# A change to a kernel

A Trainium2 kernel in Tile for eight cores. Each change is traced through the code before it is run; then its result is given, and at the end why.

## The reference

~~~python
import numpy as np
import jax
import jax.numpy as jnp
def _softmax(x, axis=-1):
    return jax.nn.softmax(x, axis=axis)
def _gelu(x):
    return jax.nn.gelu(x, approximate=True)
def _silu(x):
    return jax.nn.silu(x)
def _sigmoid(x):
    return jax.nn.sigmoid(x)
def _layernorm(x, axis=-1, eps=1e-5):
    m = jnp.mean(x, axis=axis, keepdims=True)
    v = jnp.var(x, axis=axis, keepdims=True)
    return (x - m) / jnp.sqrt(v + eps)
def _scatter_add(tgt, idx, src, axis=0):
    return tgt.at[idx].add(src)
def _segment_sum(src, seg, n):
    return jax.ops.segment_sum(src, seg, n)
kernel_name = 'mk_adj_preln_d2_adj_512_5e125e'
def setup_float32(seed: int = 0):
    np.random.seed(seed)
    _w = jnp.asarray
    def _rec_inputs():
        import jax
        import jax.numpy as jnp
        _gk = jax.random.key(0)
        x = 7.22e-05 + 1 * jax.random.normal(jax.random.fold_in(_gk, 1), (128, 128, 512), jnp.float32)
        _w = (1.0 + jnp.arange(128, dtype=jnp.float32)) ** -0.5
        _w = _w / _w.mean()
        _pij = jnp.clip(0.125 * _w[:, None] * _w[None, :], 0.0, 1.0)
        _a = jax.random.uniform(jax.random.fold_in(_gk, 2), (128, 128, 128)) < _pij
        _a = jnp.logical_or(_a, jnp.swapaxes(_a, -1, -2))
        _a = jnp.logical_or(_a, jnp.eye(128, dtype=bool))
        _af = _a.astype(jnp.float32)
        _af = _af * jax.random.uniform(jax.random.fold_in(_gk, 3), (128, 128, 128), jnp.float32, 0.05, 1)
        adj = _af
        return x, adj
    x, adj = _rec_inputs()
    def _L0_gnn_setup():
        import jax, jax.numpy as jnp
        import numpy as np
        EPS_LN = 1e-05
        def hypergraph_conv(x, adj, W, b):
            N, C, _ = adj.shape
            H = (adj != 0).astype(x.dtype)
            w = adj.reshape(N, -1)[:, :C]
            xw = jnp.einsum('ncd,hd->nch', x, W)
            Dn = jnp.einsum('nce,ne->nc', H, w)
            Dn = jnp.where(Dn > 0, 1.0 / Dn, 0.0)
            Be = H.sum(axis=1)
            Be = jnp.where(Be > 0, 1.0 / Be, 0.0)
            m = Be[:, :, None] * jnp.einsum('nce,nch->neh', H, xw)
            out = Dn[:, :, None] * jnp.einsum('nce,neh->nch', H, m)
            return out + b
        def layer_norm(x, g, b):
            mu = jnp.mean(x, axis=-1, keepdims=True)
            var = jnp.var(x, axis=-1, keepdims=True)
            return (x - mu) * jax.lax.rsqrt(var + EPS_LN) * g + b
        key = jax.random.key(0)
        ks = jax.random.split(key, 4)
        N, C, Din, Dh, Dout = (16, 1024, 512, 1024, 512)
        x = jax.random.normal(ks[0], (N, C, Din), dtype=jnp.float32)
        adj = jax.random.uniform(ks[1], (N, C, C), dtype=jnp.float32, minval=0.1, maxval=1.0)
        W1 = jax.random.normal(ks[2], (Dh, Din), dtype=jnp.float32) * (1.0 / np.sqrt(Din))
        b1 = jnp.zeros((Dh,), dtype=jnp.float32)
        gamma = jnp.ones((Dh,), dtype=jnp.float32)
        beta = jnp.zeros((Dh,), dtype=jnp.float32)
        W2 = jax.random.normal(ks[3], (Dout, Dh), dtype=jnp.float32) * (1.0 / np.sqrt(Dh))
        b2 = jnp.zeros((Dout,), dtype=jnp.float32)
        return {'x': x, 'adj': adj, 'W1': W1, 'b1': b1, 'gamma': gamma, 'beta': beta, 'W2': W2, 'b2': b2}
    _L0_gnn_all = _L0_gnn_setup()
    _L0_gnn_in = {k: v for k, v in _L0_gnn_all.items() if k in ('W1', 'b1', 'gamma', 'beta', 'W2', 'b2', )}
    del _L0_gnn_all
    def _L1_gnn_setup():
        import jax, jax.numpy as jnp
        import numpy as np
        EPS = 1e-06
        key = jax.random.key(0)
        k1, k2, k3 = jax.random.split(key, 3)
        B, N, F, O = (8, 4096, 512, 512)
        x = jax.random.normal(k1, (B, N, F), dtype=jnp.float32)
        adj = jax.random.uniform(k2, (B, N, N), dtype=jnp.float32)
        W = jax.random.normal(k3, (O, 2 * F), dtype=jnp.float32) * (1.0 / np.sqrt(2 * F))
        return {'x': x, 'adj': adj, 'W': W}
    _L1_gnn_all = _L1_gnn_setup()
    _L1_gnn_in = {k: v for k, v in _L1_gnn_all.items() if k in ('W', )}
    del _L1_gnn_all
    return {
        "x": x,
        "adj": adj,
        "L0_gnn_W1": _L0_gnn_in["W1"],
        "L0_gnn_b1": _L0_gnn_in["b1"],
        "L0_gnn_gamma": _L0_gnn_in["gamma"],
        "L0_gnn_beta": _L0_gnn_in["beta"],
        "L0_gnn_W2": _L0_gnn_in["W2"],
        "L0_gnn_b2": _L0_gnn_in["b2"],
        "L1_gnn_W": _L1_gnn_in["W"],
    }
def reference_float32(x, adj, L0_gnn_W1, L0_gnn_b1, L0_gnn_gamma, L0_gnn_beta, L0_gnn_W2, L0_gnn_b2, L1_gnn_W):
    import jax
    import jax.numpy as jnp
    def _L0_gnn_ref(x, adj, W1, b1, gamma, beta, W2, b2):
        import jax, jax.numpy as jnp
        import numpy as np
        EPS_LN = 1e-05
        def hypergraph_conv(x, adj, W, b):
            N, C, _ = adj.shape
            H = (adj != 0).astype(x.dtype)
            w = adj.reshape(N, -1)[:, :C]
            xw = jnp.einsum('ncd,hd->nch', x, W)
            Dn = jnp.einsum('nce,ne->nc', H, w)
            Dn = jnp.where(Dn > 0, 1.0 / Dn, 0.0)
            Be = H.sum(axis=1)
            Be = jnp.where(Be > 0, 1.0 / Be, 0.0)
            m = Be[:, :, None] * jnp.einsum('nce,nch->neh', H, xw)
            out = Dn[:, :, None] * jnp.einsum('nce,neh->nch', H, m)
            return out + b
        def layer_norm(x, g, b):
            mu = jnp.mean(x, axis=-1, keepdims=True)
            var = jnp.var(x, axis=-1, keepdims=True)
            return (x - mu) * jax.lax.rsqrt(var + EPS_LN) * g + b
        h = jax.nn.relu(hypergraph_conv(x, adj, W1, b1))
        h = layer_norm(h, gamma, beta)
        y = hypergraph_conv(h, adj, W2, b2)
        return y + x
    def _L1_gnn_ref(x, adj, W):
        import jax, jax.numpy as jnp
        import numpy as np
        EPS = 1e-06
        deg = jnp.sum(adj, axis=-1, keepdims=True)
        agg = jnp.einsum('bij,bjf->bif', adj, x) / jnp.maximum(deg, EPS)
        cat = jnp.concatenate([x, agg], axis=2)
        out = jnp.einsum('bnf,of->bno', cat, W)
        return jax.nn.relu(out)
    h = jnp.maximum(_layernorm(x, axis=-1), 0.0)
    x = x + _L0_gnn_ref(h, adj, L0_gnn_W1, L0_gnn_b1, L0_gnn_gamma, L0_gnn_beta, L0_gnn_W2, L0_gnn_b2)
    h = jnp.maximum(_layernorm(x, axis=-1), 0.0)
    x = x + _L1_gnn_ref(h, adj, L1_gnn_W)
    return x
def setup_inputs():
    return {k: jnp.asarray(v).astype(jnp.bfloat16) for k, v in setup_float32(0).items()}
def reference(**inputs):
    out = reference_float32(**{k: v.astype(jnp.float32) for k, v in inputs.items()})
    return jax.tree.map(lambda v: v.astype(jnp.bfloat16), out)
~~~

## The kernel

This version passes the check below.

~~~python
from contextlib import ExitStack
import concourse.bass as bass
from concourse import mybir
from concourse.libnrt import get_dma_mask_from_physical, logical_to_physical_core_id
from concourse.masks import make_identity
BF = mybir.dt.bfloat16
F32 = mybir.dt.float32
ALU = mybir.AluOpType
ACTF = mybir.ActivationFunctionType
AX = mybir.AxisListType
ENG = mybir.EngineType
P = 128
NB = 16
NP = NB // 2
D = 512
DH = 1024
KD = D // P
KH = DH // P
NARMS = 256
ND = 13
def input_shard_spec():
    return {
        "x": (("core_a", "core_b", "hbm"), None, None),
        "adj": (("core_a", "core_b", "hbm"), None, None),
    }
def kernel(tc, ins, outs):
    with ExitStack() as es:
        _kernel(tc, ins, outs, es)
def _kernel(tc, ins, outs, es):
    nc = tc.nc
    x, adj = ins["x"], ins["adj"]
    W1, b1 = ins["L0_gnn_W1"], ins["L0_gnn_b1"]
    gamma, beta = ins["L0_gnn_gamma"], ins["L0_gnn_beta"]
    W2, b2, W = ins["L0_gnn_W2"], ins["L0_gnn_b2"], ins["L1_gnn_W"]
    out = outs[0]
    def pool(name, bufs, space=None):
        kw = {} if space is None else {"space": space}
        return es.enter_context(tc.tile_pool(name=name, bufs=bufs, **kw))
    PS = bass.MemoryType.PSUM
    const = pool("const", 1)
    landp = pool("land", 1)
    dramp = pool("landd", 1, bass.MemoryType.DRAM)
    sp_ = pool("setup", 1)
    gp = pool("gp", 3)
    bp = pool("bp", 4)
    sm = pool("small", 4)
    pab = pool("pab", 2, PS)
    pc = pool("pc", 1, PS)
    pst = pool("pst", 1, PS)
    pye = pool("pye", 2, PS)
    pd = pool("pd", 2, PS)
    land_s = landp.tile([P, NB - ND, 7, D], BF, name="land_s")
    land_d = dramp.tile([ND, 7, P, D], BF, name="land_d")
    bw2_d = dramp.tile([KD, P], F32, name="bw2_d")
    chunks = [(0, 2), (2, 2), (4, 4), (8, 8)]
    chunk_of = {b: ci for ci, (s, n) in enumerate(chunks) for b in range(s, s + n)}
    xs, adjs, wbs = [], [], []
    for ci, (s, n) in enumerate(chunks):
        xs.append(sp_.tile([P, n, D], BF, name=f"x{ci}"))
        adjs.append(sp_.tile([P, n, P], BF, name=f"adj{ci}"))
        wbs.append(sp_.tile([P, n, P], BF, name=f"wb{ci}"))
    def load_adj(ci, eng):
        s, n = chunks[ci]
        eng.dma_start(out=adjs[ci][:], in_=adj[s:s + n, :, :].rearrange("n c e -> c n e"))
    def load_wb(ci, eng):
        s, n = chunks[ci]
        eng.dma_start(out=wbs[ci][:], in_=adj[s:s + n, 0, :].partition_broadcast(P))
    def load_x(ci, eng):
        s, n = chunks[ci]
        eng.dma_start(out=xs[ci][:], in_=x[s:s + n, :, :].rearrange("n c d -> c n d"))
    w1t = const.tile([P, KD, DH], BF, name="w1t")
    w2t = const.tile([P, KH, D], BF, name="w2t")
    wt = const.tile([P, KH, D], BF, name="wt")
    vec = const.tile([24, P], BF, name="vec")
    b2b = const.tile([P, D], BF, name="b2b")
    load_adj(0, nc.sync)
    load_wb(0, nc.scalar)
    load_x(0, nc.sync)
    nc.sync.dma_start_transpose(out=w1t[:], in_=W1[:, :])
    nc.gpsimd.dma_start(out=vec[0:8, :], in_=b1[:].rearrange("(k p) -> k p", p=P))
    nc.gpsimd.dma_start(out=vec[8:16, :], in_=gamma[:].rearrange("(k p) -> k p", p=P))
    nc.gpsimd.dma_start(out=vec[16:24, :], in_=beta[:].rearrange("(k p) -> k p", p=P))
    load_adj(1, nc.sync)
    load_wb(1, nc.sync)
    load_x(1, nc.sync)
    nc.sync.dma_start_transpose(out=w2t[:], in_=W2[:, :])
    load_adj(2, nc.sync)
    load_wb(2, nc.sync)
    load_x(2, nc.sync)
    nc.sync.dma_start(out=b2b[:], in_=b2[:].partition_broadcast(P))
    load_adj(3, nc.sync)
    load_wb(3, nc.sync)
    ident = const.tile([P, P], BF, name="ident")
    make_identity(nc, ident[:])
    eps = const.tile([P, 1], F32, name="eps")
    nc.vector.memset(eps[:], 1e-5)
    ones = const.tile([P, P], BF, name="ones")
    nc.vector.memset(ones[:], 1.0)
    warm = const.tile([P, 1], F32, name="warm")
    nc.scalar.activation(warm[:], eps[:], ACTF.Sqrt)
    vcol = const.tile([P, 24], F32, name="vcol")
    gcol = const.tile([P, KH], BF, name="gcol")
    bcol = const.tile([P, KH], BF, name="bcol")
    gb = const.tile([P, KH, P], BF, name="gb")
    w2c = const.tile([P, KH, D], BF, name="w2c")
    wmean = const.tile([P, D], F32, name="wmean")
    bw2c = const.tile([P, KD], F32, name="bw2c")
    bw2 = const.tile([P, D], F32, name="bw2")
    def prep_vec():
        vps = pd.tile([P, 24], BF, tag="d", name="vps")
        nc.tensor.transpose(vps[:], vec[:], ident[0:24, 0:24])
        nc.vector.tensor_copy(vcol[:], vps[:])
        nc.vector.tensor_scalar(out=gcol[:], in0=vcol[:, 8:16], scalar1=1.0 / DH, scalar2=None, op0=ALU.mult)
        nc.vector.tensor_copy(bcol[:], vcol[:, 16:24])
        nc.vector.tensor_copy(gb[:], gcol[:].unsqueeze(2).to_broadcast([P, KH, P]))
    def prep_w2():
        mps = pc.tile([P, D], F32, tag="c", name="mps")
        for k in range(KH):
            nc.tensor.matmul(mps[:], lhsT=gb[:, k, :], rhs=w2t[:, k, :], start=(k == 0), stop=(k == KH - 1))
        nc.scalar.copy(wmean[:], mps[:])
        bps = pst.tile([P, KD], F32, tag="s", name="bps")
        for o in range(KD):
            for k in range(KH):
                nc.tensor.matmul(bps[:, o:o + 1], lhsT=w2t[:, k, o * P:(o + 1) * P], rhs=bcol[:, k:k + 1],
                                 start=(k == 0), stop=(k == KH - 1))
        nc.scalar.copy(bw2c[:], bps[:])
        nc.sync.dma_start(out=bw2_d[:, :].rearrange("o p -> p o"), in_=bw2c[:])
        nc.sync.dma_start(out=bw2[:], in_=bw2_d[:, :].rearrange("o p -> (o p)").partition_broadcast(P))
        for k in range(KH):
            if k > 4:
                w2g = gp.tile([P, D], BF, tag="w2g", name="w2g", bufs=2)
                nc.scalar.activation(w2g[:], w2t[:, k, :], ACTF.Copy, scale=vcol[:, 8 + k:9 + k])
                nc.gpsimd.tensor_tensor(out=w2c[:, k, :], in0=w2g[:], in1=wmean[:], op=ALU.subtract)
                continue
            nc.vector.scalar_tensor_tensor(out=w2c[:, k, :], in0=w2t[:, k, :], scalar=vcol[:, 8 + k:9 + k], in1=wmean[:],
                                           op0=ALU.mult, op1=ALU.subtract)
    st = {}
    def setup_h(ci):
        s, n = chunks[ci]
        at, wb = adjs[ci], wbs[ci]
        T = lambda nm: sp_.tile([P, n, P], BF, name=f"{nm}{ci}")
        H, HT, HDT = T("H"), T("HT"), T("HDT")
        nc.vector.tensor_scalar(out=H[:], in0=at[:], scalar1=0.0, scalar2=None, op0=ALU.not_equal)
        (nc.gpsimd if ci == 3 else nc.vector).tensor_tensor(out=wb[:], in0=H[:], in1=wb[:], op=ALU.mult)
        if ci < 2:
            hps = pd.tile([P, n, P], BF, tag="d", name="hps")
            for b in range(n):
                nc.tensor.transpose(hps[:, b, :], H[:, b, :], ident[:])
            nc.scalar.copy(HT[:], hps[:])
        else:
            nc.sync.dma_start_transpose(out=HT[:], in_=H[:].rearrange("p n e -> p (n e)"))
        dn = sp_.tile([P, n], F32, name=f"dn{ci}")
        nc.vector.tensor_reduce(out=dn[:], in_=wb[:], axis=AX.X, op=ALU.add)
        dpos = sp_.tile([P, n], F32, name=f"dpos{ci}")
        nc.vector.tensor_scalar(out=dpos[:], in0=dn[:], scalar1=0.0, scalar2=None, op0=ALU.is_gt)
        nc.vector.tensor_scalar(out=dn[:], in0=dn[:], scalar1=1e-30, scalar2=None, op0=ALU.max)
        nc.vector.reciprocal(dn[:], dn[:])
        nc.vector.tensor_tensor(out=dn[:], in0=dn[:], in1=dpos[:], op=ALU.mult)
        if ci < 3:
            for b in range(n):
                nc.vector.tensor_scalar(out=wb[:, b, :], in0=H[:, b, :], scalar1=dn[:, b:b + 1], scalar2=None, op0=ALU.mult)
        else:
            nc.gpsimd.tensor_tensor(out=wb[:], in0=H[:], in1=dn[:].unsqueeze(2).to_broadcast([P, n, P]), op=ALU.mult)
        st["h", ci] = H
        st["c", ci] = (HT, HDT)
    def setup_be(ci):
        s, n = chunks[ci]
        H = st["h", ci]
        bps = pst.tile([P, n], F32, tag="s", name="beps")
        for b in range(n):
            nc.tensor.matmul(bps[:, b:b + 1], lhsT=H[:, b, :], rhs=ones[:, 0:1], start=True, stop=True)
        be = sp_.tile([P, n], F32, name=f"be{ci}")
        bpos = sp_.tile([P, n], F32, name=f"bpos{ci}")
        nc.vector.tensor_scalar(out=bpos[:], in0=bps[:], scalar1=0.0, scalar2=None, op0=ALU.is_gt)
        nc.vector.tensor_scalar(out=be[:], in0=bps[:], scalar1=1.0, scalar2=None, op0=ALU.max)
        nc.vector.reciprocal(be[:], be[:])
        nc.vector.tensor_tensor(out=be[:], in0=be[:], in1=bpos[:], op=ALU.mult)
        st["be", ci] = be
    def setup_hd(ci):
        s, n = chunks[ci]
        HT, HDT = st["c", ci]
        wb, be = wbs[ci], st["be", ci]
        if ci < 2:
            dps = pd.tile([P, n, P], BF, tag="d", name="hdps")
            for b in range(n):
                nc.tensor.transpose(dps[:, b, :], wb[:, b, :], ident[:])
            src = dps
        else:
            nc.sync.dma_start_transpose(out=HDT[:], in_=wb[:].rearrange("p n e -> p (n e)"))
            src = HDT
        if ci < 3:
            for b in range(n):
                nc.vector.tensor_scalar(out=HDT[:, b, :], in0=src[:, b, :], scalar1=be[:, b:b + 1], scalar2=None, op0=ALU.mult)
        else:
            nc.gpsimd.tensor_tensor(out=HDT[:], in0=HDT[:], in1=be[:].unsqueeze(2).to_broadcast([P, n, P]), op=ALU.mult)
    def setup_an(ci):
        s, n = chunks[ci]
        at = adjs[ci]
        dg = sp_.tile([P, n], F32, name=f"dg{ci}")
        nc.vector.tensor_reduce(out=dg[:], in_=at[:], axis=AX.X, op=ALU.add)
        nc.vector.tensor_scalar(out=dg[:], in0=dg[:], scalar1=1e-6, scalar2=None, op0=ALU.max)
        nc.vector.reciprocal(dg[:], dg[:])
        if ci < 2:
            for b in range(n):
                nc.vector.tensor_scalar(out=at[:, b, :], in0=at[:, b, :], scalar1=dg[:, b:b + 1], scalar2=None, op0=ALU.mult)
        else:
            nc.gpsimd.tensor_tensor(out=at[:], in0=at[:], in1=dg[:].unsqueeze(2).to_broadcast([P, n, P]), op=ALU.mult)
        anT = sp_.tile([P, n, P], BF, name=f"anT{ci}")
        if ci < 2:
            nps = pd.tile([P, n, P], BF, tag="d", name="nps")
            for b in range(n):
                nc.tensor.transpose(nps[:, b, :], at[:, b, :], ident[:])
            nc.scalar.copy(anT[:], nps[:])
        else:
            nc.sync.dma_start_transpose(out=anT[:], in_=at[:].rearrange("p n e -> p (n e)"))
        st["an", ci] = anT
    def ln_small(mv, n, tag):
        sd = sm.tile([P, n], F32, tag=f"sd{tag}", name="sd")
        nc.scalar.activation(sd[:], mv[:, :, 1], ACTF.Sqrt, bias=eps[:])
        rs = sm.tile([P, n], F32, tag=f"rs{tag}", name="rs")
        nc.vector.reciprocal(rs[:], sd[:])
        nm = sm.tile([P, n], F32, tag=f"nm{tag}", name="nm")
        nc.vector.scalar_tensor_tensor(out=nm[:], in0=mv[:, :, 0], scalar=-1.0, in1=rs[:], op0=ALU.mult, op1=ALU.mult)
        return rs, nm
    def ln1(p):
        ci = chunk_of[2 * p]
        o = 2 * p - chunks[ci][0]
        xt = xs[ci]
        mv = sm.tile([P, 2, 2], F32, tag="mv1", name="mv1")
        for b in range(2):
            bs = sm.tile([P, 6], F32, tag="bs1", name="bs1")
            nc.vector.bn_stats(out=bs[:], in_=xt[:, o + b, :])
            nc.vector.bn_aggr(out=mv[:, b, :], in_=bs[:])
        rs, nm = ln_small(mv, 2, "a")
        h = gp.tile([P, 2, D], BF, tag="h", name="h", bufs=5)
        for b in range(2):
            nc.scalar.activation(h[:, b, :], xt[:, o + b, :], ACTF.Relu, bias=nm[:, b:b + 1], scale=rs[:, b:b + 1])
        st["h", p, 0] = h
    def resid(p):
        ci = chunk_of[2 * p]
        o = 2 * p - chunks[ci][0]
        xt, h = xs[ci], st["h", p, 0]
        t = gp.tile([P, 2, D], BF, tag="t", name="t", bufs=3)
        for b in range(2):
            nc.gpsimd.tensor_tensor(out=t[:, b, :], in0=xt[:, o + b, :], in1=b2b[:], op=ALU.add)
            nc.gpsimd.tensor_tensor(out=t[:, b, :], in0=t[:, b, :], in1=h[:, b, :], op=ALU.add)
        st["t", p] = t
    def stage_g(p):
        ci = chunk_of[2 * p]
        o = 2 * p - chunks[ci][0]
        HT, HDT = st["c", ci]
        aps = pst.tile([P, 2, P], F32, tag="s", name="aps")
        for b in range(2):
            nc.tensor.matmul(aps[:, b, :], lhsT=HT[:, o + b, :], rhs=HDT[:, o + b, :], start=True, stop=True)
        AT = gp.tile([P, 2, P], BF, tag="AT", name="AT", bufs=5)
        nc.scalar.copy(AT[:], aps[:])
        st["AT", p] = AT
    def stage_a(p):
        h, AT = st["h", p, 0], st["AT", p]
        aht = gp.tile([P, KD, 2 * P], BF, tag="aht", name="aht")
        for k2 in range(KD // 2):
            ps = pd.tile([P, 2, 2, P], F32, tag="d", name="psa")
            for kk in range(2):
                k = 2 * k2 + kk
                for b in range(2):
                    nc.tensor.matmul(ps[:, kk, b, :], lhsT=h[:, b, k * P:(k + 1) * P], rhs=AT[:, b, :], start=True, stop=True)
            (nc.scalar.copy if k2 else nc.vector.tensor_copy)(aht[:, 2 * k2:2 * k2 + 2, :], ps[:].rearrange("p k b c -> p k (b c)"))
        st["aht", p] = aht
    def stage_b(p, half):
        aht = st["aht", p]
        if half == 0:
            st["r", p] = gp.tile([P, 2, KH, 2 * P], BF, tag="r", name="r")
        r = st["r", p]
        for m2 in range(half * KH // 4, (half + 1) * KH // 4):
            ps = pab.tile([P, 2, 2 * P], F32, tag="ab", name="psb")
            for mm in range(2):
                m = 2 * m2 + mm
                for k in range(KD):
                    nc.tensor.matmul(ps[:, mm, :], lhsT=w1t[:, k, m * P:(m + 1) * P], rhs=aht[:, k, :], start=(k == 0), stop=(k == KD - 1))
            for mm in range(2):
                m = 2 * m2 + mm
                nc.scalar.activation(r[:, 0, m, :], ps[:, mm, :], ACTF.Relu, bias=vcol[:, m:m + 1])
    def tree(p, half):
        r = st["r", p]
        s0, s1, s2 = half * 4, half * 4 + 2, half * 4 + 4
        nc.vector.tensor_tensor(out=r[:, 1, s0:s2, :], in0=r[:, 0, s0:s2, :], in1=r[:, 0, s0:s2, :], op=ALU.mult)
        t2 = gp.tile([P, 2, 2, 2 * P], BF, tag="t2", name="t2", bufs=2)
        nc.vector.tensor_tensor(out=t2[:], in0=r[:, :, s0:s1, :], in1=r[:, :, s1:s2, :], op=ALU.add)
        th = gp.tile([P, 2, 2 * P], BF, tag=f"th{half}", name="th", bufs=2)
        nc.vector.tensor_tensor(out=th[:], in0=t2[:, :, 0, :], in1=t2[:, :, 1, :], op=ALU.add)
        st["th", p, half] = th
        if half == 1:
            t1 = gp.tile([P, 2, 2 * P], BF, tag="t1", name="t1", bufs=2)
            (nc.gpsimd if p else nc.vector).tensor_tensor(out=t1[:], in0=st["th", p, 0][:], in1=th[:], op=ALU.add)
            st["t1", p] = t1
    def stats(p):
        t1 = st["t1", p]
        sps = pst.tile([P, 2, 2], F32, tag="s", name="sps")
        for j in range(2):
            for b in range(2):
                nc.tensor.matmul(sps[:, j, b:b + 1], lhsT=t1[:, j, b * P:(b + 1) * P], rhs=ones[:, 0:1], start=True, stop=True)
        m = sm.tile([P, 2, 2], F32, tag="m", name="m")
        nc.vector.tensor_scalar(out=m[:], in0=sps[:], scalar1=1.0 / DH, scalar2=None, op0=ALU.mult)
        v = sm.tile([P, 2], F32, tag="v", name="v")
        nc.vector.tensor_tensor(out=v[:], in0=m[:, 0, :], in1=m[:, 0, :], op=ALU.mult)
        nc.vector.tensor_tensor(out=v[:], in0=m[:, 1, :], in1=v[:], op=ALU.subtract)
        nc.vector.tensor_scalar(out=v[:], in0=v[:], scalar1=0.0, scalar2=None, op0=ALU.max)
        sd = sm.tile([P, 2], F32, tag="sdc", name="sdc")
        nc.scalar.activation(sd[:], v[:], ACTF.Sqrt, bias=eps[:])
        rs = sm.tile([P, 2], F32, tag="rsc", name="rsc")
        nc.vector.reciprocal(rs[:], sd[:])
        st["rs", p] = rs
    def stage_c(i):
        p, b = divmod(i, 2)
        r = st["r", p]
        cps = pc.tile([P, D], F32, tag="c", name="cps")
        for k in range(KH):
            nc.tensor.matmul(cps[:], lhsT=r[:, 0, k, b * P:(b + 1) * P], rhs=w2c[:, k, :], start=(k == 0), stop=(k == KH - 1))
        rs = st["rs", p]
        xw = bp.tile([P, D], BF, tag="xw", name="xw")
        nc.vector.scalar_tensor_tensor(out=xw[:], in0=cps[:], scalar=rs[:, b:b + 1], in1=bw2[:], op0=ALU.mult, op1=ALU.add)
        st["xw", i] = xw
    def stage_y(i):
        p, b = divmod(i, 2)
        AT, t, xw = st["AT", p], st["t", p], st["xw", i]
        yps = pye.tile([P, D], F32, tag="ye", name="yps")
        nc.tensor.matmul(yps[:], lhsT=AT[:, b, :], rhs=xw[:], start=True, stop=True)
        x1 = bp.tile([P, D], F32, tag="x1", name="x1")
        nc.vector.tensor_tensor(out=x1[:], in0=yps[:], in1=t[:, b, :], op=ALU.add)
        bs = sm.tile([P, 6], F32, tag="bs2", name="bs2")
        nc.vector.bn_stats(out=bs[:], in_=x1[:])
        mv = sm.tile([P, 1, 2], F32, tag="mv2", name="mv2")
        nc.vector.bn_aggr(out=mv[:, 0, :], in_=bs[:])
        rs, nm = ln_small(mv, 1, "b")
        h2 = bp.tile([P, D], BF, tag="h2", name="h2")
        nc.scalar.activation(h2[:], x1[:], ACTF.Relu, bias=nm[:], scale=rs[:])
        st["x1", i], st["h2", i] = x1, h2
    def stage_d(i):
        ci = chunk_of[i]
        o = i - chunks[ci][0]
        anT = st["an", ci]
        h2 = st["h2", i]
        cat = bp.tile([P, KD, 2, P], BF, tag="cat", name="cat")
        for k2 in range(KD // 2):
            dps = pd.tile([P, 2, 2, P], F32, tag="d", name="dps")
            for kk in range(2):
                k = 2 * k2 + kk
                nc.tensor.matmul(dps[:, kk, 0, :], lhsT=h2[:, k * P:(k + 1) * P], rhs=ident[:], start=True, stop=True)
                nc.tensor.matmul(dps[:, kk, 1, :], lhsT=h2[:, k * P:(k + 1) * P], rhs=anT[:, o, :], start=True, stop=True)
            nc.scalar.copy(cat[:, 2 * k2:2 * k2 + 2, :, :], dps[:])
        st["cat", i] = cat
    def stage_e(i):
        cat, x1 = st["cat", i], st["x1", i]
        late = i >= NB - 2
        ops = (pab if late else pye).tile([P, D], F32, tag="ab" if late else "ye", name="ops")
        j = 0
        for k in range(KD):
            for half in range(2):
                nc.tensor.matmul(ops[:], lhsT=cat[:, k, half, :], rhs=wt[:, half * KD + k, :], start=(j == 0), stop=(j == KH - 1))
                j += 1
        ob = bp.tile([P, D], BF, tag="ob", name="ob", bufs=10)
        nc.vector.scalar_tensor_tensor(out=ob[:], in0=ops[:], scalar=0.0, in1=x1[:], op0=ALU.max, op1=ALU.add)
        send(i, ob, coll["cc"])
    out_r = out[:, :, :].rearrange("(r n) c d -> n r c d", r=8)
    def send(n, ob, cc):
        for arm in tc.SwitchCoreId([ENG.Pool, ENG.SP], n=NARMS):
            lg = arm.logical
            rank = lg % 8
            phys = lambda r: logical_to_physical_core_id(lg - rank + r, arm.node_id_4, trn_type="TRN2")
            root = phys(0)
            if rank == 0:
                if n == 0:
                    cc.wait_entry_barrier(synchronizes=[])
                total = sum(bin(get_dma_mask_from_physical(phys(r), root)).count("1") for r in range(1, 8))
                nc.sync.dma_start(out=out[n, :, :], in_=ob[:])
                if n < ND:
                    src, dst = land_d[n, :, :, :], out_r[n, 1:8, :, :]
                else:
                    src, dst = land_s[:, n - ND, :, :], out_r[n, 1:8, :, :].rearrange("r c d -> c r d")
                cc.wait_inc(cc.sems[n], total, acquire=[src])
                nc.sync.dma_start(out=dst, in_=src)
            else:
                dst = land_d[n, rank - 1, :, :] if n < ND else land_s[:, n - ND, rank - 1, :]
                cc.remote_dma(dst, ob[:], remote_sem=cc.sems[n], pid=root % 8, routing_id=arm.pa.rid,
                              dma_engine_mask=get_dma_mask_from_physical(phys(rank), root))
    coll = {}
    def open_cc():
        coll["cc"] = es.enter_context(tc.collective(replica_groups=[list(range(8))], shared_outs=[land_d[:], land_s[:]], sems=NB))
    with tc.manual_schedule(engines={ENG.PE}):
        setup_h(0)
        setup_be(0)
        setup_hd(0)
        ln1(0)
        stage_g(0)
        prep_vec()
        stage_a(0)
        stage_b(0, 0)
        setup_h(1)
        setup_be(1)
        stage_b(0, 1)
        setup_hd(1)
        ln1(1)
        prep_w2()
        stage_g(1)
        stage_a(1)
        resid(0)
        tree(0, 0)
        tree(0, 1)
        stage_b(1, 0)
        stats(0)
        setup_h(2)
        setup_be(2)
        setup_hd(2)
        nc.sync.dma_start_transpose(out=wt[:], in_=W[:, :])
        load_x(3, nc.sync)
        ln1(2)
        stage_b(1, 1)
        for i in range(NB):
            p, b = divmod(i, 2)
            q = p + 2
            if i == 0:
                stage_g(2)
                stage_c(0)
                stage_a(2)
            else:
                if b == 0 and q < NP:
                    stage_a(q)
                stage_c(i)
            if b == 1 and p + 1 < NP:
                stats(p + 1)
            if i >= 2:
                stage_e(i - 2)
            elif q < NP:
                stage_b(q, b)
            if b == 1 and q + 1 < NP:
                stage_g(q + 1)
            stage_y(i)
            if i == 0:
                setup_an(0)
                tree(1, 0)
                tree(1, 1)
            elif i == 1:
                tree(2, 0)
                tree(2, 1)
                setup_an(1)
            elif b == 1 and q < NP:
                tree(q, 0)
            elif b == 0 and p > 1 and q - 1 < NP:
                tree(q - 1, 1)
            if i >= 1:
                stage_d(i - 1)
            if i >= 2 and q < NP:
                stage_b(q, b)
            if b == 0 and q + 1 < NP:
                ln1(q + 1)
            if b == 0 and p + 1 < NP:
                resid(p + 1)
            if i == 0:
                setup_h(3)
                setup_an(2)
            if i == 1:
                setup_be(3)
                setup_hd(3)
                setup_an(3)
                open_cc()
        stage_e(NB - 2)
        stage_d(NB - 1)
        stage_e(NB - 1)
~~~

## The check

Each version is built for the chip and then run in the instruction-level simulator with its race detector on. The run must end, and the outputs must be finite and agree with the reference within bounds. A version can fail by a data race, a semaphore race, a deadlock, NaN or inf, wrong values, a read of memory that it has not written, or a refusal by the build. The simulator fills memory that was never written with NaN and refuses most reads of bytes that still belong to an earlier tile. Tile gives a tile its slot at its first write; tiles of one tag take their slots in the order in which the code first writes them, while other ready work may be reordered; a deadlock over slots is found when the kernel is built.

## Change 1, to the kernel above

~~~diff
--- before.py
+++ after.py
@@ -51,7 +51,6 @@
     pd = pool("pd", 2, PS)
     land_s = landp.tile([P, NB - ND, 7, D], BF, name="land_s")
     land_d = dramp.tile([ND, 7, P, D], BF, name="land_d")
-    bw2_d = dramp.tile([KD, P], F32, name="bw2_d")
     chunks = [(0, 2), (2, 2), (4, 4), (8, 8)]
     chunk_of = {b: ci for ci, (s, n) in enumerate(chunks) for b in range(s, s + n)}
     xs, adjs, wbs = [], [], []
@@ -73,75 +72,79 @@
     wt = const.tile([P, KH, D], BF, name="wt")
     vec = const.tile([24, P], BF, name="vec")
     b2b = const.tile([P, D], BF, name="b2b")
-    load_adj(0, nc.sync)
-    load_wb(0, nc.scalar)
-    load_x(0, nc.sync)
-    nc.sync.dma_start_transpose(out=w1t[:], in_=W1[:, :])
-    nc.gpsimd.dma_start(out=vec[0:8, :], in_=b1[:].rearrange("(k p) -> k p", p=P))
-    nc.gpsimd.dma_start(out=vec[8:16, :], in_=gamma[:].rearrange("(k p) -> k p", p=P))
-    nc.gpsimd.dma_start(out=vec[16:24, :], in_=beta[:].rearrange("(k p) -> k p", p=P))
-    load_adj(1, nc.sync)
-    load_wb(1, nc.sync)
-    load_x(1, nc.sync)
-    nc.sync.dma_start_transpose(out=w2t[:], in_=W2[:, :])
-    load_adj(2, nc.sync)
-    load_wb(2, nc.sync)
-    load_x(2, nc.sync)
-    nc.sync.dma_start(out=b2b[:], in_=b2[:].partition_broadcast(P))
-    load_adj(3, nc.sync)
-    load_wb(3, nc.sync)
     ident = const.tile([P, P], BF, name="ident")
-    make_identity(nc, ident[:])
     eps = const.tile([P, 1], F32, name="eps")
-    nc.vector.memset(eps[:], 1e-5)
     ones = const.tile([P, P], BF, name="ones")
-    nc.vector.memset(ones[:], 1.0)
     warm = const.tile([P, 1], F32, name="warm")
-    nc.scalar.activation(warm[:], eps[:], ACTF.Sqrt)
+    def begin():
+        load_adj(0, nc.sync)
+        load_wb(0, nc.scalar)
+        load_x(0, nc.sync)
+        nc.sync.dma_start(out=vec[0:8, :], in_=b1[:].rearrange("(k p) -> k p", p=P))
+        nc.scalar.dma_start(out=vec[8:16, :], in_=gamma[:].rearrange("(k p) -> k p", p=P))
+        nc.sync.dma_start_transpose(out=w1t[:], in_=W1[:, :])
+        make_identity(nc, ident[:])
+        nc.gpsimd.dma_start(out=vec[16:24, :], in_=beta[:].rearrange("(k p) -> k p", p=P))
+        load_adj(1, nc.sync)
+        load_wb(1, nc.sync)
+        load_x(1, nc.sync)
+        nc.sync.dma_start(out=b2b[:], in_=b2[:].partition_broadcast(P))
+        nc.sync.dma_start_transpose(out=w2t[:], in_=W2[:, :])
+        load_adj(2, nc.sync)
+        load_wb(2, nc.sync)
+        load_x(2, nc.sync)
+        nc.vector.memset(eps[:], 1e-5)
+        nc.vector.memset(ones[:], 1.0)
+        nc.scalar.activation(warm[:], eps[:], ACTF.Sqrt)
     vcol = const.tile([P, 24], F32, name="vcol")
-    gcol = const.tile([P, KH], BF, name="gcol")
-    bcol = const.tile([P, KH], BF, name="bcol")
-    gb = const.tile([P, KH, P], BF, name="gb")
+    gbcol = const.tile([P, KH, 2], BF, name="gbcol")
+    wdiag = const.tile([P, 2, KD, P], BF, name="wdiag")
     w2c = const.tile([P, KH, D], BF, name="w2c")
     wmean = const.tile([P, D], F32, name="wmean")
-    bw2c = const.tile([P, KD], F32, name="bw2c")
+    wsum = const.tile([P, 2, KD], F32, name="wsum")
     bw2 = const.tile([P, D], F32, name="bw2")
     def prep_vec():
         vps = pd.tile([P, 24], BF, tag="d", name="vps")
         nc.tensor.transpose(vps[:], vec[:], ident[0:24, 0:24])
         nc.vector.tensor_copy(vcol[:], vps[:])
-        nc.vector.tensor_scalar(out=gcol[:], in0=vcol[:, 8:16], scalar1=1.0 / DH, scalar2=None, op0=ALU.mult)
-        nc.vector.tensor_copy(bcol[:], vcol[:, 16:24])
-        nc.vector.tensor_copy(gb[:], gcol[:].unsqueeze(2).to_broadcast([P, KH, P]))
-    def prep_w2():
-        mps = pc.tile([P, D], F32, tag="c", name="mps")
-        for k in range(KH):
-            nc.tensor.matmul(mps[:], lhsT=gb[:, k, :], rhs=w2t[:, k, :], start=(k == 0), stop=(k == KH - 1))
-        nc.scalar.copy(wmean[:], mps[:])
-        bps = pst.tile([P, KD], F32, tag="s", name="bps")
+        nc.vector.tensor_scalar(out=gbcol[:, :, 0], in0=vcol[:, 8:16], scalar1=1.0 / DH, scalar2=None, op0=ALU.mult)
+        nc.vector.tensor_copy(gbcol[:, :, 1], vcol[:, 16:24])
+    def prep_sums():
+        bps = pst.tile([P, KD, 2], F32, tag="s", name="bps")
         for o in range(KD):
             for k in range(KH):
-                nc.tensor.matmul(bps[:, o:o + 1], lhsT=w2t[:, k, o * P:(o + 1) * P], rhs=bcol[:, k:k + 1],
+                nc.tensor.matmul(bps[:, o, :], lhsT=w2t[:, k, o * P:(o + 1) * P], rhs=gbcol[:, k, :],
                                  start=(k == 0), stop=(k == KH - 1))
-        nc.scalar.copy(bw2c[:], bps[:])
-        nc.sync.dma_start(out=bw2_d[:, :].rearrange("o p -> p o"), in_=bw2c[:])
-        nc.sync.dma_start(out=bw2[:], in_=bw2_d[:, :].rearrange("o p -> (o p)").partition_broadcast(P))
-        for k in range(KH):
-            if k > 4:
-                w2g = gp.tile([P, D], BF, tag="w2g", name="w2g", bufs=2)
-                nc.scalar.activation(w2g[:], w2t[:, k, :], ACTF.Copy, scale=vcol[:, 8 + k:9 + k])
-                nc.gpsimd.tensor_tensor(out=w2c[:, k, :], in0=w2g[:], in1=wmean[:], op=ALU.subtract)
-                continue
-            nc.vector.scalar_tensor_tensor(out=w2c[:, k, :], in0=w2t[:, k, :], scalar=vcol[:, 8 + k:9 + k], in1=wmean[:],
-                                           op0=ALU.mult, op1=ALU.subtract)
+        nc.vector.tensor_copy(wsum[:], bps[:].rearrange("p o j -> p j o"))
+        for j in range(2):
+            for o in range(KD):
+                nc.vector.tensor_scalar(out=wdiag[:, j, o, :], in0=ident[:], scalar1=wsum[:, j, o:o + 1], scalar2=None, op0=ALU.mult)
+    def prep_rows():
+        mps = pc.tile([P, D], F32, tag="c", name="mps")
+        nc.tensor.matmul(mps[:], lhsT=ones[:], rhs=wdiag[:, 0, :, :], start=True, stop=True)
+        b2ps = pye.tile([P, D], F32, tag="ye", name="b2ps")
+        nc.tensor.matmul(b2ps[:], lhsT=ones[:], rhs=wdiag[:, 1, :, :], start=True, stop=True)
+        nc.scalar.copy(wmean[:], mps[:])
+        nc.scalar.copy(bw2[:], b2ps[:])
+    w2gs = {}
+    def prep_w2g(ks):
+        for k in ks:
+            w2g = gp.tile([P, D], BF, tag="w2g", name="w2g", bufs=3)
+            nc.scalar.activation(w2g[:], w2t[:, k, :], ACTF.Copy, scale=vcol[:, 8 + k:9 + k])
+            w2gs[k] = w2g
+    def prep_w2c(ks):
+        for k in ks:
+            if k in w2gs:
+                nc.gpsimd.tensor_tensor(out=w2c[:, k, :], in0=w2gs[k][:], in1=wmean[:], op=ALU.subtract)
+            else:
+                nc.vector.scalar_tensor_tensor(out=w2c[:, k, :], in0=w2t[:, k, :], scalar=vcol[:, 8 + k:9 + k], in1=wmean[:],
+                                               op0=ALU.mult, op1=ALU.subtract)
     st = {}
     def setup_h(ci):
         s, n = chunks[ci]
-        at, wb = adjs[ci], wbs[ci]
         T = lambda nm: sp_.tile([P, n, P], BF, name=f"{nm}{ci}")
         H, HT, HDT = T("H"), T("HT"), T("HDT")
-        nc.vector.tensor_scalar(out=H[:], in0=at[:], scalar1=0.0, scalar2=None, op0=ALU.not_equal)
-        (nc.gpsimd if ci == 3 else nc.vector).tensor_tensor(out=wb[:], in0=H[:], in1=wb[:], op=ALU.mult)
+        nc.vector.tensor_scalar(out=H[:], in0=adjs[ci][:], scalar1=0.0, scalar2=None, op0=ALU.not_equal)
         if ci < 2:
             hps = pd.tile([P, n, P], BF, tag="d", name="hps")
             for b in range(n):
@@ -149,20 +152,23 @@
             nc.scalar.copy(HT[:], hps[:])
         else:
             nc.sync.dma_start_transpose(out=HT[:], in_=H[:].rearrange("p n e -> p (n e)"))
+        st["h", ci] = H
+        st["c", ci] = (HT, HDT)
+    def setup_dn(ci):
+        s, n = chunks[ci]
+        wb, H = wbs[ci], st["h", ci]
+        (nc.gpsimd if ci == 3 else nc.vector).tensor_tensor(out=wb[:], in0=H[:], in1=wb[:], op=ALU.mult)
         dn = sp_.tile([P, n], F32, name=f"dn{ci}")
         nc.vector.tensor_reduce(out=dn[:], in_=wb[:], axis=AX.X, op=ALU.add)
-        dpos = sp_.tile([P, n], F32, name=f"dpos{ci}")
-        nc.vector.tensor_scalar(out=dpos[:], in0=dn[:], scalar1=0.0, scalar2=None, op0=ALU.is_gt)
-        nc.vector.tensor_scalar(out=dn[:], in0=dn[:], scalar1=1e-30, scalar2=None, op0=ALU.max)
-        nc.vector.reciprocal(dn[:], dn[:])
-        nc.vector.tensor_tensor(out=dn[:], in0=dn[:], in1=dpos[:], op=ALU.mult)
+        dr = sp_.tile([P, n], F32, name=f"dr{ci}")
+        nc.vector.tensor_scalar(out=dr[:], in0=dn[:], scalar1=1e-30, scalar2=None, op0=ALU.max)
+        nc.vector.reciprocal(dr[:], dr[:])
+        nc.vector.scalar_tensor_tensor(out=dn[:], in0=dn[:], scalar=0.0, in1=dr[:], op0=ALU.is_gt, op1=ALU.mult)
         if ci < 3:
             for b in range(n):
                 nc.vector.tensor_scalar(out=wb[:, b, :], in0=H[:, b, :], scalar1=dn[:, b:b + 1], scalar2=None, op0=ALU.mult)
         else:
             nc.gpsimd.tensor_tensor(out=wb[:], in0=H[:], in1=dn[:].unsqueeze(2).to_broadcast([P, n, P]), op=ALU.mult)
-        st["h", ci] = H
-        st["c", ci] = (HT, HDT)
     def setup_be(ci):
         s, n = chunks[ci]
         H = st["h", ci]
@@ -170,11 +176,8 @@
         for b in range(n):
             nc.tensor.matmul(bps[:, b:b + 1], lhsT=H[:, b, :], rhs=ones[:, 0:1], start=True, stop=True)
         be = sp_.tile([P, n], F32, name=f"be{ci}")
-        bpos = sp_.tile([P, n], F32, name=f"bpos{ci}")
-        nc.vector.tensor_scalar(out=bpos[:], in0=bps[:], scalar1=0.0, scalar2=None, op0=ALU.is_gt)
         nc.vector.tensor_scalar(out=be[:], in0=bps[:], scalar1=1.0, scalar2=None, op0=ALU.max)
         nc.vector.reciprocal(be[:], be[:])
-        nc.vector.tensor_tensor(out=be[:], in0=be[:], in1=bpos[:], op=ALU.mult)
         st["be", ci] = be
     def setup_hd(ci):
         s, n = chunks[ci]
@@ -222,7 +225,7 @@
         nm = sm.tile([P, n], F32, tag=f"nm{tag}", name="nm")
         nc.vector.scalar_tensor_tensor(out=nm[:], in0=mv[:, :, 0], scalar=-1.0, in1=rs[:], op0=ALU.mult, op1=ALU.mult)
         return rs, nm
-    def ln1(p):
+    def ln1_stats(p):
         ci = chunk_of[2 * p]
         o = 2 * p - chunks[ci][0]
         xt = xs[ci]
@@ -231,11 +234,24 @@
             bs = sm.tile([P, 6], F32, tag="bs1", name="bs1")
             nc.vector.bn_stats(out=bs[:], in_=xt[:, o + b, :])
             nc.vector.bn_aggr(out=mv[:, b, :], in_=bs[:])
-        rs, nm = ln_small(mv, 2, "a")
+        st["mv", p] = mv
+    def ln1_h(p, both=False):
+        ci = chunk_of[2 * p]
+        o = 2 * p - chunks[ci][0]
+        xt = xs[ci]
+        rs, nm = ln_small(st["mv", p], 2, "a")
         h = gp.tile([P, 2, D], BF, tag="h", name="h", bufs=5)
         for b in range(2):
-            nc.scalar.activation(h[:, b, :], xt[:, o + b, :], ACTF.Relu, bias=nm[:, b:b + 1], scale=rs[:, b:b + 1])
+            if b and both:
+                nc.vector.tensor_scalar(out=h[:, b, :], in0=xt[:, o + b, :], scalar1=rs[:, b:b + 1], scalar2=nm[:, b:b + 1],
+                                        op0=ALU.mult, op1=ALU.add)
+                nc.vector.tensor_scalar(out=h[:, b, :], in0=h[:, b, :], scalar1=0.0, scalar2=None, op0=ALU.max)
+            else:
+                nc.scalar.activation(h[:, b, :], xt[:, o + b, :], ACTF.Relu, bias=nm[:, b:b + 1], scale=rs[:, b:b + 1])
         st["h", p, 0] = h
+    def ln1(p):
+        ln1_stats(p)
+        ln1_h(p)
     def resid(p):
         ci = chunk_of[2 * p]
         o = 2 * p - chunks[ci][0]
@@ -291,14 +307,20 @@
         st["th", p, half] = th
         if half == 1:
             t1 = gp.tile([P, 2, 2 * P], BF, tag="t1", name="t1", bufs=2)
-            (nc.gpsimd if p else nc.vector).tensor_tensor(out=t1[:], in0=st["th", p, 0][:], in1=th[:], op=ALU.add)
+            nc.gpsimd.tensor_tensor(out=t1[:], in0=st["th", p, 0][:], in1=th[:], op=ALU.add)
             st["t1", p] = t1
+    def square(p, half):
+        r = st["r", p]
+        nc.gpsimd.tensor_tensor(out=r[:, 1, half * 4:half * 4 + 4, :], in0=r[:, 0, half * 4:half * 4 + 4, :],
+                                in1=r[:, 0, half * 4:half * 4 + 4, :], op=ALU.mult)
     def stats(p):
-        t1 = st["t1", p]
         sps = pst.tile([P, 2, 2], F32, tag="s", name="sps")
+        r, t1 = st["r", p], st.get(("t1", p))
         for j in range(2):
             for b in range(2):
-                nc.tensor.matmul(sps[:, j, b:b + 1], lhsT=t1[:, j, b * P:(b + 1) * P], rhs=ones[:, 0:1], start=True, stop=True)
+                for k in range(KH if t1 is None else 1):
+                    lhsT = r[:, j, k, b * P:(b + 1) * P] if t1 is None else t1[:, j, b * P:(b + 1) * P]
+                    nc.tensor.matmul(sps[:, j, b:b + 1], lhsT=lhsT, rhs=ones[:, 0:1], start=(k == 0), stop=(t1 is not None or k == KH - 1))
         m = sm.tile([P, 2, 2], F32, tag="m", name="m")
         nc.vector.tensor_scalar(out=m[:], in0=sps[:], scalar1=1.0 / DH, scalar2=None, op0=ALU.mult)
         v = sm.tile([P, 2], F32, tag="v", name="v")
@@ -331,10 +353,13 @@
         nc.vector.bn_stats(out=bs[:], in_=x1[:])
         mv = sm.tile([P, 1, 2], F32, tag="mv2", name="mv2")
         nc.vector.bn_aggr(out=mv[:, 0, :], in_=bs[:])
-        rs, nm = ln_small(mv, 1, "b")
+        st["x1", i], st["mv2", i] = x1, mv
+    def stage_h2(i):
+        x1 = st["x1", i]
+        rs, nm = ln_small(st["mv2", i], 1, "b")
         h2 = bp.tile([P, D], BF, tag="h2", name="h2")
         nc.scalar.activation(h2[:], x1[:], ACTF.Relu, bias=nm[:], scale=rs[:])
-        st["x1", i], st["h2", i] = x1, h2
+        st["h2", i] = h2
     def stage_d(i):
         ci = chunk_of[i]
         o = i - chunks[ci][0]
@@ -387,82 +412,100 @@
     def open_cc():
         coll["cc"] = es.enter_context(tc.collective(replica_groups=[list(range(8))], shared_outs=[land_d[:], land_s[:]], sems=NB))
     with tc.manual_schedule(engines={ENG.PE}):
-        setup_h(0)
-        setup_be(0)
-        setup_hd(0)
-        ln1(0)
-        stage_g(0)
-        prep_vec()
-        stage_a(0)
-        stage_b(0, 0)
-        setup_h(1)
-        setup_be(1)
-        stage_b(0, 1)
-        setup_hd(1)
-        ln1(1)
-        prep_w2()
-        stage_g(1)
-        stage_a(1)
-        resid(0)
-        tree(0, 0)
-        tree(0, 1)
-        stage_b(1, 0)
-        stats(0)
-        setup_h(2)
-        setup_be(2)
-        setup_hd(2)
-        nc.sync.dma_start_transpose(out=wt[:], in_=W[:, :])
-        load_x(3, nc.sync)
-        ln1(2)
-        stage_b(1, 1)
-        for i in range(NB):
+        with tc.manual_schedule(engines={ENG.DVE, ENG.Activation, ENG.Pool, ENG.SP}):
+            begin()
+            setup_h(0)
+            setup_dn(0)
+            setup_be(0)
+            ln1_stats(0)
+            setup_hd(0)
+            ln1_h(0, both=True)
+            stage_g(0)
+            prep_vec()
+            stage_a(0)
+            resid(0)
+            stage_b(0, 0)
+            square(0, 0)
+            setup_h(1)
+            setup_dn(1)
+            setup_be(1)
+            ln1_stats(1)
+            stage_b(0, 1)
+            square(0, 1)
+            setup_hd(1)
+            ln1_h(1, both=True)
+            stage_g(1)
+            setup_h(2)
+            setup_dn(2)
+            prep_sums()
+            prep_w2g([5, 6, 7])
+            prep_rows()
+            stage_a(1)
+            prep_w2c([5, 6, 7])
+            setup_be(2)
+            setup_hd(2)
+            load_adj(3, nc.sync)
+            load_wb(3, nc.sync)
+            load_x(3, nc.sync)
+            nc.sync.dma_start_transpose(out=wt[:], in_=W[:, :])
+            stage_b(1, 0)
+            prep_w2c([0, 1, 2, 3, 4])
+            ln1(2)
+            stage_b(1, 1)
+            resid(1)
+            stats(0)
+            stage_g(2)
+            stage_c(0)
+            stage_a(2)
+            tree(1, 0)
+            stage_b(2, 0)
+            stage_y(0)
+            stage_h2(0)
+            tree(1, 1)
+            setup_an(0)
+            stage_c(1)
+            stats(1)
+            ln1_stats(3)
+            stage_b(2, 1)
+            stage_g(3)
+            stage_y(1)
+            setup_h(3)
+            stage_d(0)
+            stage_h2(1)
+            ln1_h(3)
+            setup_dn(3)
+            setup_be(3)
+            setup_an(2)
+            setup_hd(3)
+            setup_an(1)
+            setup_an(3)
+            tree(2, 0)
+            tree(2, 1)
+        open_cc()
+        for i in range(2, NB):
             p, b = divmod(i, 2)
             q = p + 2
-            if i == 0:
-                stage_g(2)
-                stage_c(0)
-                stage_a(2)
-            else:
-                if b == 0 and q < NP:
-                    stage_a(q)
-                stage_c(i)
+            if b == 0 and q < NP:
+                stage_a(q)
+            stage_c(i)
             if b == 1 and p + 1 < NP:
                 stats(p + 1)
-            if i >= 2:
-                stage_e(i - 2)
-            elif q < NP:
-                stage_b(q, b)
+            stage_e(i - 2)
             if b == 1 and q + 1 < NP:
                 stage_g(q + 1)
             stage_y(i)
-            if i == 0:
-                setup_an(0)
-                tree(1, 0)
-                tree(1, 1)
-            elif i == 1:
-                tree(2, 0)
-                tree(2, 1)
-                setup_an(1)
-            elif b == 1 and q < NP:
+            stage_h2(i)
+            if b == 1 and q < NP:
                 tree(q, 0)
             elif b == 0 and p > 1 and q - 1 < NP:
                 tree(q - 1, 1)
-            if i >= 1:
-                stage_d(i - 1)
-            if i >= 2 and q < NP:
+            stage_d(i - 1)
+            if q < NP:
                 stage_b(q, b)
             if b == 0 and q + 1 < NP:
                 ln1(q + 1)
-            if b == 0 and p + 1 < NP:
+            if b == 0 and p < NP - 1:
                 resid(p + 1)
-            if i == 0:
-                setup_h(3)
-                setup_an(2)
-            if i == 1:
-                setup_be(3)
-                setup_hd(3)
-                setup_an(3)
-                open_cc()
         stage_e(NB - 2)
         stage_d(NB - 1)
         stage_e(NB - 1)
~~~

### Trace

1. The hunks, in order.
- `bw2_d` (DRAM) goes. The opening loads, `make_identity`, the memsets and `warm` move into `begin()`. Two `vec` loads move to SP and ACT, and `load_adj(3)`/`load_wb(3)` leave the opening.
- `gcol`, `bcol`, `gb` and `bw2c` become `gbcol`, `wdiag` and `wsum`. `prep_w2` splits into `prep_sums` (tag "s"), `prep_rows` (tags "c" and "ye"), `prep_w2g` (tag "w2g", bufs 2 to 3) and `prep_w2c`.
- `setup_h` splits off `setup_dn`; `dpos` and `bpos` go and `dr` comes.
- `ln1` splits into `ln1_stats` and `ln1_h`, with a DVE path for b=1.
- `t1` is always added on Pool. `square` is new, and `stats` may read `r` directly.
- `stage_y` splits off `stage_h2`.
- The prologue, with iterations 0 and 1 unrolled, sits under a manual schedule of DVE, ACT, Pool and SP inside that of PE. The loop starts at 2.

2. Do all early reads have a writer before them in code order, now that five engines keep that order? `begin()` writes `adjs[0]`, `wbs[0]`, `xs[0]`, `vec[0:24]`, `w1t`, `ident`, chunks 1 and 2, `b2b`, `w2t`, `eps` and `ones`. The three `vec` pieces cover rows 0-7, 8-15 and 16-23, so the transpose reads 24 written rows. `warm` reads `eps` after its memset. The first readers (`setup_h(0)` for `ident`, `setup_be(0)` for `ones`, `ln1_h(0)` for `eps`) all come later. Chunk 3 is loaded before `setup_h(3)`. `ln1_stats(3)` reads batches 6 and 7, which are chunk 2, so `load_x(3)` is needed only by `ln1(4)` at i=2. No reader precedes its writer here.

3. Does the new row construction give the old numbers? `bps[:, o, :]` is [128,2]. For each o the eight matmuls sum `w2t[:, k, o*P:(o+1)*P]` against `gbcol[:, k, :]`, so bps[p,o,0] is the mean of gamma·W2 for output o*128+p, and column 1 is the beta sum. Each o's start clears the bank's bits but not its data, and the earlier groups are already complete, so o=0..2 survive o=3. The copy through `"p o j -> p j o"` matches `wsum` [P,2,4]. `wdiag[:, j, o, :]` is ident scaled per partition by wsum[p,j,o]. `ones.T @ wdiag[:, j]` sums over p, giving every row element (o,p) = wsum[p,j,o], width 512, exactly one bank. The layout agrees with `wmean` and `bw2` [P,512].

4. Rounding: `wdiag` is bf16. The mean of W2 rows is near 1/1024, so its rounding is about 2e-6. Over 1024 hidden values, normalised by rs, that shifts a result by a few thousandths, of the order of the bf16 rounding already in `w2c`. bw2 is zero in the given inputs. This is no route to wrong values.

5. Tag "w2g": `prep_w2g([5, 6, 7])` writes three tiles on ACT before any Pool reader. Those readers wait for `wmean`, whose ACT copy comes after the three writes. Two slots would lock ACT, since write 3 needs a release that depends on a later ACT copy. The diff gives `bufs=3`, so k=5,6,7 take slots 0,1,2 and nothing waits. `prep_w2c([0, 1, 2, 3, 4])` finds those k absent from `w2gs` and uses DVE. All eight slices exist before `stage_c(0)`.

6. PSUM tags. pst has one slot: each `beps`, `bps`, `aps` and `sps` is read right after its matmuls. In `prep_rows` `mps` takes pc and `b2ps` takes a pye slot, both copied out at once. `hps`, `hdps`, `vps`, `psa`, `nps` and `dps` are drained before two more tiles of pd are needed. The bank count stays 2+1+1+2+2 = 8. No holder outlives the next request in code order.

7. `square(0, half)` writes `r[:, 1, 0:4]` then `r[:, 1, 4:8]` on Pool, from SBUF, after the matching `stage_b(0, half)`. `tree(0, ...)` is gone, so `st.get(("t1", 0))` is None and `stats(0)` runs k=0..7 for both j over slices 0..7. All are written: j=0 by ReLU, j=1 by `square`. The four column groups are serial, with start only at k=0, so a later start cannot hurt a finished column. For p=1, t1 exists, k is 0 only, and start and stop are both true.

8. Slots of "r" (3): r0, r1 and r2 come in the prologue. r3 comes at i=2 in `stage_b(3, 0)` and needs r0 released, whose last readers are `stage_c(1)` and `stats(0)`, both in the prologue. r4 at i=4 needs r1, last read by `stage_c(3)` at i=3. r7 at i=10 needs r4, last read by `stage_c(9)` at i=9. The ring turns.

9. Other rings.
- "h" (5): h5 at i=4 takes h0, last read by `resid(0)` and `stage_a(0)`.
- "t" (3): t3 at i=4 takes t0, last read by `stage_y(1)`.
- "AT" (5): AT5 from `stage_g(5)` at i=5 takes AT0, done after `stage_y(1)`.
- "x1" (4): x1(4) takes x1(0), read by `stage_e(0)` at i=2.
- "h2" (4): h2(1) is written in the prologue and read by `stage_d(1)` at i=2, before h2(5) needs the slot.
- "mv1" lives only until `ln1_h`, with at most one outstanding.

None forms a cycle.

10. Does the loop from 2 miss a call? `resid`: 0 and 1 in the prologue, then 2..7 for i=2..12. `stage_a`: 0,1,2, then 3 at i=2 up to 7 at i=10. `stage_g`: 0..3, then 4 at i=3 up to 7 at i=9. `stage_b(2, *)` is in the prologue and 3 starts at i=2. `tree(2, *)` is in the prologue; `tree(3, 0)` is at i=3 and `tree(3, 1)` at i=4, before `stats(3)` at i=5. `stats`: 0, 1, then 2 at i=3, before `stage_c(4)`. `ln1`: 0..3, then 4 at i=2. `stage_d(0)` precedes the loop, `stage_e(0)` is at i=2, and the tail covers 14 and 15. `open_cc()` precedes the first `send`.

11. Mathematics of the degrees. dn=0 gives `is_gt` 0 times 1e30, which is 0. An empty hyperedge now gets be=1 instead of 0, but its H column is zero, so its term vanishes. The split `setup_dn` reads H and wb before overwriting wb; `setup_hd` follows it for every chunk. `setup_an` alters `adjs[ci]` only after H was taken.

12. Operand legality. Pool's new operations touch only `r`, `w2g`, `wmean`, `w2c`, `th` and t1, all SBUF. The DVE path in `ln1_h` has two fp32 [P,1] scalars, which share a dtype as the Trainium skill's "DVE: scalar operands, raw-bit mode, write accounting and state across instructions" demands. The two SBUF inputs of the new `scalar_tensor_tensor` start at partition 0, so the quadrant hang has no A.

13. DMAs. All crossbar transposes remain on `nc.sync`, one stream, so the two-stream corruption named in "DMA: Bandwidth & Descriptors" does not arise. The removed DRAM round trip had both its write and its reader removed.

14. Space: w2g adds 1024 bytes, `wdiag` (2048) replaces `gb` (2048), and the rest are padded crumbs. The sum is roughly 203,500 bytes against about 212,800, so about 9 KiB remain.

15. Nested manual schedules: the builder's handling of the inner block is not printed. In code order each producer precedes its consumer and, by steps 5 to 9, each slot's release precedes its reuse, so fixed order gives no cycle. The riskiest new access is the third `w2g` write ahead of its readers, closed by `bufs=3`. Next is `stats(0)` reading `r[:, 1]`, closed by the two `square` calls. No fault was found; the forecast is that the version passes.

Verdict before the run: it passes the check (chance of passing: 86 in 100).

### Result

The version passed the check.

## Why change 1 passed

A near version gave wrong values:

~~~text
AssertionError: relative error 1.281698e+01 > 2e-2
assert 12.816983673847002 < 0.02
~~~

From that version to this one (the hunks that bear on the fault; one other is left out):

~~~diff
--- before.py
+++ after.py
@@ -433,71 +436,75 @@
             ln1_h(1, both=True)
             stage_g(1)
+            setup_h(2)
+            setup_dn(2)
             prep_sums()
-            setup_h(2)
-            load_adj(3, nc.sync)
-            load_wb(3, nc.sync)
-            setup_dn(2)
             prep_w2g([5, 6, 7])
             prep_rows()
             stage_a(1)
             prep_w2c([5, 6, 7])
+            setup_be(2)
+            setup_hd(2)
+            load_adj(3, nc.sync)
+            load_wb(3, nc.sync)
+            load_x(3, nc.sync)
+            nc.sync.dma_start_transpose(out=wt[:], in_=W[:, :])
             stage_b(1, 0)
-            setup_be(2)
             prep_w2c([0, 1, 2, 3, 4])
-            setup_hd(2)
-            nc.sync.dma_start_transpose(out=wt[:], in_=W[:, :])
-            load_x(3, nc.sync)
             ln1(2)
             stage_b(1, 1)
             resid(1)
-        for i in range(NB):
+            stats(0)
+            stage_g(2)
+            stage_c(0)
+            stage_a(2)
+            tree(1, 0)
+            stage_b(2, 0)
+            stage_y(0)
+            stage_h2(0)
+            tree(1, 1)
+            setup_an(0)
+            stage_c(1)
+            stats(1)
+            ln1_stats(3)
+            stage_b(2, 1)
+            stage_g(3)
+            stage_y(1)
+            setup_h(3)
+            stage_d(0)
+            stage_h2(1)
+            ln1_h(3)
+            setup_dn(3)
+            setup_be(3)
+            setup_an(2)
+            setup_hd(3)
+            setup_an(1)
+            setup_an(3)
+            tree(2, 0)
+            tree(2, 1)
+        open_cc()
+        for i in range(2, NB):
             p, b = divmod(i, 2)
             q = p + 2
-            if i == 0:
-                stats(0)
-                stage_g(2)
-                stage_c(0)
-                stage_a(2)
-            else:
-                if b == 0 and q < NP:
-                    stage_a(q)
-                stage_c(i)
+            if b == 0 and q < NP:
+                stage_a(q)
+            stage_c(i)
             if b == 1 and p + 1 < NP:
                 stats(p + 1)
-            if i >= 2:
-                stage_e(i - 2)
-            elif q < NP:
-                stage_b(q, b)
+            stage_e(i - 2)
             if b == 1 and q + 1 < NP:
                 stage_g(q + 1)
             stage_y(i)
-            if i == 0:
-                setup_an(0)
-                tree(1, 0)
-                tree(1, 1)
-            elif i == 1:
-                tree(2, 0)
-                tree(2, 1)
-                setup_an(1)
-            elif b == 1 and q < NP:
+            stage_h2(i)
+            if b == 1 and q < NP:
                 tree(q, 0)
             elif b == 0 and p > 1 and q - 1 < NP:
                 tree(q - 1, 1)
-            if i >= 1:
-                stage_d(i - 1)
-            if i >= 2 and q < NP:
+            stage_d(i - 1)
+            if q < NP:
                 stage_b(q, b)
             if b == 0 and q + 1 < NP:
                 ln1(q + 1)
-            if b == 0 and 0 < p < NP - 1:
+            if b == 0 and p < NP - 1:
                 resid(p + 1)
-            if i == 0:
-                setup_h(3)
-                setup_an(2)
-            if i == 1:
-                setup_be(3)
-                setup_hd(3)
-                setup_an(3)
-                open_cc()
         stage_e(NB - 2)
         stage_d(NB - 1)
~~~

The easiest place to break is the split of `setup_h`. In the earlier passing kernel that function also masked `wb`, formed `dn` and wrote H·dn back. Here `setup_h` does only H and HT, so every chunk needs its own `setup_dn` call before `setup_hd`. This version has four, the last in the prologue: `setup_dn(3)`, after `setup_h(3)` and before `setup_hd(3)`.

The near version calls `setup_dn(2)` but has no chunk 3 call. At i == 0 it runs `setup_h(3)` and `setup_an(2)`, and at i == 1 `setup_be(3)`, `setup_hd(3)`, `setup_an(3)`. So `wbs[3]` keeps what `load_wb(3)` brought: row 0 of each `adj`, broadcast to all partitions. `setup_hd(3)` transposes and scales that into HDT, and `stage_g(4)` to `stage_g(7)` build AT from it. Batches 8 to 15, half of each core's 16, use a wrong matrix.

All those bytes are written, finite and ordered, so only the comparison can object: `relative error 1.281698e+01 > 2e-2`. The rule comes from the code: the reference multiplies by Dn, and only `setup_dn` puts it in `wb`. The message names no batch, but the missing call follows from the printed lines.

On a chip. No chip run of this version is shown, and a pass in the simulator leaves that open.

The trace in hindsight. The forecast was right. Step 11 decided it: "`setup_hd` follows it for every chunk" is the property that the near version lacks, though the step does not list the four calls. Step 10, which counts the calls, leaves `setup_dn` out. The recounts agree: 8 PSUM banks, three `w2g` slots for k = 5, 6, 7, r3 at i=2 and r7 at i=10, and about 203,500 bytes. Step 15 left the nested manual schedule as an unprinted point of the builder; the result settles that this nesting builds and runs in the simulator. The two-slot `w2g` lock of step 5 is not run.

To carry over. When a setup function is split in two and its callers are unrolled by hand, count the calls of each half per chunk: a missed in-place step such as `setup_dn(3)` leaves loaded, finite data that only the reference comparison catches.
